# A change to a kernel

A Trainium2 kernel in Tile. Each change is traced through the code before it is run; then its result is given, and at the end why.

## The inputs

From the reference program:

~~~python
kernel_name = 'mk_seq_preln_d1_jaxref_r4_56402a'
_drawn_inputs = setup_inputs
def setup_inputs(seed: int=0):
    np.random.seed(seed)
    _w = jnp.asarray
    def _L0_attn_setup():
        import jax, jax.numpy as jnp
        import numpy as np
        EMBED_DIM = 512
        NUM_HEADS = 32
        HEAD_DIM = EMBED_DIM // NUM_HEADS
        BATCH = 2
        SEQ_LEN = 512
        key = jax.random.key(seed)
        ks = jax.random.split(key, 5)
        scale = 1.0 / np.sqrt(EMBED_DIM)
        x = jax.random.normal(ks[0], (BATCH, SEQ_LEN, EMBED_DIM), dtype=jnp.float32)
        Wq = jax.random.normal(ks[1], (EMBED_DIM, EMBED_DIM), dtype=jnp.float32) * scale
        Wk = jax.random.normal(ks[2], (EMBED_DIM, EMBED_DIM), dtype=jnp.float32) * scale
        Wv = jax.random.normal(ks[3], (EMBED_DIM, EMBED_DIM), dtype=jnp.float32) * scale
        Wo = jax.random.normal(ks[4], (EMBED_DIM, EMBED_DIM), dtype=jnp.float32) * scale
        return {'x': x, 'Wq': Wq, 'Wk': Wk, 'Wv': Wv, 'Wo': Wo}
    _L0_attn_in = _L0_attn_setup()
    def _L0_ffn_setup():
        import jax, jax.numpy as jnp
        import numpy as np
        HIDDEN = 512
        INTER = 1376
        LUT_SIZE = 16
        def _ghost_linear(x, idx, lut):
            w = lut[idx]
            return jnp.einsum('bsh,oh->bso', x, w)
        key = jax.random.key(seed)
        k_x, k_lut, k_g, k_u, k_d = jax.random.split(key, 5)
        x = jax.random.normal(k_x, (2, 1024, HIDDEN), dtype=jnp.float32)
        lut = jax.random.normal(k_lut, (LUT_SIZE,), dtype=jnp.float32) * 0.02
        gate_idx = jax.random.randint(k_g, (INTER, HIDDEN), 0, LUT_SIZE, dtype=jnp.int32)
        up_idx = jax.random.randint(k_u, (INTER, HIDDEN), 0, LUT_SIZE, dtype=jnp.int32)
        down_idx = jax.random.randint(k_d, (HIDDEN, INTER), 0, LUT_SIZE, dtype=jnp.int32)
        return {'x': x, 'lut': lut, 'gate_idx': gate_idx, 'up_idx': up_idx, 'down_idx': down_idx}
    _L0_ffn_in = _L0_ffn_setup()
    _d = {'L0_attn_x': _L0_attn_in['x'], 'L0_attn_Wq': _L0_attn_in['Wq'], 'L0_attn_Wk': _L0_attn_in['Wk'], 'L0_attn_Wv': _L0_attn_in['Wv'], 'L0_attn_Wo': _L0_attn_in['Wo'], 'L0_ffn_lut': _L0_ffn_in['lut'], 'L0_ffn_gate_idx': _L0_ffn_in['gate_idx'], 'L0_ffn_up_idx': _L0_ffn_in['up_idx'], 'L0_ffn_down_idx': _L0_ffn_in['down_idx']}
    _x0 = _d['L0_attn_x']
    _d['L0_attn_x'] = jax.random.normal(jax.random.fold_in(jax.random.key(seed), 1), (2, 2048, 512), dtype=_x0.dtype)
    del _x0
    return _d
def setup_inputs(seed=0):
    import zlib
    import numpy as np
    out = dict(_drawn_inputs(seed))
    spreads = {}
    factors = {}
    for name, (base, spread) in spreads.items():
        noise = np.random.default_rng([zlib.crc32(name.encode()), seed]).standard_normal(out[name].shape)
        drawn = base * np.exp(spread * noise) if base else spread * noise
        out[name] = jnp.asarray(drawn.astype(out[name].dtype))
    for name, factor in factors.items():
        out[name] = (out[name] * factor).astype(out[name].dtype)
    return out
~~~

## The kernel

This version passes the check below. Parts that the changes do not touch are left out, as marked.

~~~python
from contextlib import ExitStack
import concourse.bass as bass
import concourse.tile as tile
from concourse import mybir
from concourse._compat import with_exitstack
from concourse.masks import make_identity
F32 = mybir.dt.float32
BF16 = mybir.dt.bfloat16
I32 = mybir.dt.int32
I16 = mybir.dt.int16
AF = mybir.ActivationFunctionType
ALU = mybir.AluOpType
AX = mybir.AxisListType
ENG = mybir.EngineType
PSUM = bass.MemoryType.PSUM
DRAM = bass.MemoryType.DRAM
P = 128
H = 256
EPS = 1e-5
QK_SCALE = 0.25
@with_exitstack
def tile_attn_ffn(
# ... lines 23 to 34 left out
):
    nc = tc.nc
    B, S, E = x.shape
    KB = E // P
    NLUT = lut.shape[1]
    INTER = down_idx.shape[0]
    J = 4
    CH = J * P
    NCH = B * S // CH
    CPB = S // CH
    NBLK = NCH * J
    NPR = NCH // 2
    FT = [(f, min(P, INTER - f)) for f in range(0, INTER, P)]
    NFT = len(FT)
    NPAIR = NFT // 2
    assert E == 512 and NLUT == 16 and S % CH == 0 and NFT == 2 * NPAIR + 1
    assert B == 2 and NCH == 8
    Q = 32
# ... lines 53 to 56 left out
    )
    const = ctx.enter_context(tc.tile_pool(name="const", bufs=1))
    small = ctx.enter_context(tc.tile_pool(name="small", bufs=3))
    wdp = ctx.enter_context(tc.tile_pool(name="wdp", bufs=1))
    dram = ctx.enter_context(tc.tile_pool(name="dram", bufs=1, space=DRAM))
    ident = const.tile([P, P], F32, tag="ident", name="ident")
    lut_sb = const.tile([P, NLUT], F32, tag="lut", name="lut_sb")
    lut_x = const.tile([P, NLUT // 2], I32, tag="lutx", name="lut_x")
    eps_sb = const.tile([P, 1], F32, tag="eps", name="eps_sb")
    lut_i = lut_sb.bitcast(I32)
    wd = wdp.tile([P, NFT, E], F32, tag="wd", name="wd")
    nd = dram.tile([NCH, P, KB, J, P], F32, tag="nd", name="nd")
    xnd = dram.tile([NCH, P, KB, J, P], F32, tag="xnd", name="xnd")
    hd = dram.tile([NCH, NFT, P, CH], F32, tag="hd", name="hd")
    keep = tc.alloc_tile_pool(name="keep", bufs=1)
    def room(tag, name):
        return keep.tile([P, J, E], F32, tag=tag, name=name)
    wgu = tc.alloc_tile_pool(name="wgu", bufs=1)
    sums = tc.alloc_tile_pool(name="sums", bufs=10)
    gub = tc.alloc_tile_pool(name="gub", bufs=1, side="right")
    xnp = tc.alloc_tile_pool(name="xnp", bufs=1, side="right")
    def sub(dest, a, b):
        nc.vector.tensor_tensor(dest, a, b, ALU.subtract)
    def add(dest, a, b):
        nc.vector.tensor_tensor(dest, a, b, ALU.add)
    class Norm:
        def __init__(self, c, name, back=None):
            self.name, self.back = f"{name}{c}", back
            if back:
                self.std, self.mean = back.rstd, back.nmr
            self.rstd = const.tile([P, J], F32, tag=f"rstd_{self.name}", name=f"rstd_{self.name}")
            self.nmr = const.tile([P, J], F32, tag=f"nmr_{self.name}", name=f"nmr_{self.name}")
            self.minus, self.scale = -1.0, 1.0
        def stats(self, j, block):
            if j == 0:
                self.mv = small.tile([P, J, 2], F32, tag="mv", name=f"mv_{self.name}")
                self.r0 = small.tile([P, J], F32, tag="r0", name=f"r0_{self.name}")
                self.q = small.tile([P, J], F32, tag="q", name=f"q_{self.name}")
            st = small.tile([P, 6], F32, tag="st", name=f"st_{self.name}_{j}")
            nc.vector.bn_stats(st, block)
            nc.vector.bn_aggr(self.mv[:, j, :], st)
        def sums(self, j, total, block):
            if j == 0:
                self.mv = small.tile([P, J, 2], F32, tag="mv", name=f"mv_{self.name}")
                self.r0 = small.tile([P, J], F32, tag="r0", name=f"r0_{self.name}")
                self.q = small.tile([P, J], F32, tag="q", name=f"q_{self.name}")
            mean, var = self.mv[:, j, 0:1], self.mv[:, j, 1:2]
            junk = xnp.tile([P, E], BF16, tag="junk", name=f"junk_{self.name}_{j}", bufs=1)
            nc.scalar.mul(mean, total, -1.0 / E)
            nc.scalar.activation(junk, block, AF.Square, bias=mean, accum_out=var)
            self.minus, self.scale = 1.0, 1.0 / E
        def sqrt(self, a, b):
            nc.scalar.activation(self.r0[:, a:b], self.mv[:, a:b, 1], AF.Sqrt, bias=eps_sb, scale=self.scale)
        def first(self, block):
            self.xn = xnp.tile([P, KB, 2, P], F32, tag="xn", name=f"xn_{self.name}_0", bufs=2)
            x = block.rearrange("p (i e) -> p i e", i=KB)
            half = KB // 2
            self.rest(0, 1, lambda: nc.vector.tensor_scalar(
                self.xn[:, half:, 0, :], x[:, half:, :], self.mv[:, 0, 0:1], self.rstd[:, 0:1],
                ALU.subtract, ALU.mult,
            ))
            nc.scalar.activation(
                self.xn[:, :half, 0, :], x[:, :half, :], AF.Identity,
                bias=self.nmr[:, 0:1], scale=self.rstd[:, 0:1],
            )
        def rest(self, a, b, between=lambda: None):
            r0, q = self.r0[:, a:b], self.q[:, a:b]
            mean, var = self.mv[:, a:b, 0], self.mv[:, a:b, 1]
            rstd, nmr = self.rstd[:, a:b], self.nmr[:, a:b]
            stt = nc.vector.scalar_tensor_tensor
            nc.vector.reciprocal(r0, r0)
            if self.scale != 1.0:
                nc.vector.tensor_scalar_mul(var, var, self.scale)
            stt(q, var, EPS, r0, ALU.add, ALU.mult)
            stt(q, q, -0.5, r0, ALU.mult, ALU.mult)
            stt(rstd, q, 1.5, r0, ALU.add, ALU.mult)
            between()
            stt(nmr, mean, self.minus, rstd, ALU.mult, ALU.mult)
            if self.back:
                nc.vector.reciprocal(self.std[:, a:b], rstd)
                nc.vector.tensor_scalar_mul(self.mean[:, a:b], mean, -self.minus)
        def pair(self, j, block, quarters=False):
            if j % 2 == 0:
                self.xn = xnp.tile([P, KB, 2, P], F32, tag="xn", name=f"xn_{self.name}_{j}", bufs=2)
            to = self.xn[:, :, j % 2, :]
            if quarters:
                to = to.rearrange("p i (m a) -> p m i a", a=Q)
                block = block.rearrange("p (m i a) -> p m i a", i=KB, a=Q)
            else:
                block = block.rearrange("p (i e) -> p i e", i=KB)
            self.normed(j, block, to)
            return self.xn
        def store(self, j, dest):
            if j % 2:
                nc.scalar.dma_start(dest[:, :, j - 1 : j + 1, :], self.xn)
        def undone(self, j, xn, to):
            nc.scalar.activation(
                to.rearrange("p (m i a) -> p i m a", i=KB, a=Q),
                xn.rearrange("p i (m a) -> p i m a", a=Q), AF.Identity,
                bias=self.mean[:, j : j + 1], scale=self.std[:, j : j + 1],
            )
        def normed(self, j, block, to):
            nc.scalar.activation(
                to, block, AF.Identity, bias=self.nmr[:, j : j + 1],
                scale=self.rstd[:, j : j + 1],
            )
    class Job:
        def __init__(self, name, rows, cols, load, dest, after, gate):
            self.name, self.rows, self.cols = name, rows, cols
            self.load, self.dest, self.after, self.gate = load, dest, after, gate
        def fetch(self, queue=nc.gpsimd):
            self.idx = gub.tile([P, 512], I32, tag="idx", name=f"idx_{self.name}", bufs=2)[
                : self.rows, : self.cols
            ]
            self.load(queue, self.idx)
        def cast(self):
            self.b3 = self.bits("b3", 2)
            nc.scalar.copy(self.b3, self.idx)
        def bits(self, tag, bufs):
            t = gub.tile([P, 512], I16, tag=tag, name=f"{tag}_{self.name}", bufs=bufs)
            return t[: self.rows, : self.cols]
        def ops(self):
            rows, f, idx, b3 = self.rows, self.cols / 1024, self.idx, self.b3
            vec = nc.vector
            w = self.dest()
            b1, b2 = self.bits("b1", 1), self.bits("b2", 1)
            vec.tensor_scalar(b1, b3, 2, None, ALU.bitwise_and)
            vec.tensor_scalar(b2, b3, 4, None, ALU.bitwise_and)
            yield 0.2 + 0.54 * f
            vec.tensor_scalar(idx, idx, 31, 31, ALU.logical_shift_left, ALU.arith_shift_right)
            yield 0.1 + 0.55 * f
            vec.tensor_scalar(b3, b3, 8, None, ALU.bitwise_and)
            yield 0.1 + 0.27 * f
            masks = [None, b1, b2, b3]
            def pick(level, at, dest):
                if level == 1:
                    k = at // 2
                    vec.tensor_scalar(
                        dest.bitcast(I32), idx, lut_x[:rows, k : k + 1],
                        lut_i[:rows, at : at + 1], ALU.bitwise_and, ALU.bitwise_xor,
                    )
                    yield 0.2 + 0.55 * f
                    return
                yield from pick(level - 1, at, dest)
                half = 1 << (level - 1)
                t = gub.tile(
                    [P, 512], F32, tag="pick", name=f"{self.name}_{level}_{at}", bufs=3
                )[:rows, : self.cols]
                yield from pick(level - 1, at + half, t)
                vec.copy_predicated(dest, masks[level - 1], t)
                yield 0.1 + 1.17 * f
            yield from pick(4, 0, w)
            yield from self.after()
    gw, gu = {}, {}
    l2a, l2b = {}, {}
    passed = [0]
    def gate_job(f):
        f0, rows = FT[f]
        n = KB * rows
        def load(queue, idx):
            queue.dma_start(idx, gate_idx[:, KB * f0 : KB * f0 + n])
        def dest():
            t = wgu.tile([P, KB, P], F32, tag="wg", name=f"wg_{f}", bufs=3)
            gw[f] = t.rearrange("p k r -> p (k r)")[:, :n]
            return gw[f]
        def after():
            gw[f] = gw[f].rearrange("p (k r) -> p k r", k=KB)
            if f % 2 and f > 1:
                t = wgu.tile([P, 4, P], F32, tag="l", name=f"l_{f}", bufs=1)
                a11, a12 = gw[f - 1][:, 2, :], gw[f - 1][:, 3, :]
                a21, a22 = gw[f][:, 2, :], gw[f][:, 3, :]
                s1, s2, s3, s4 = (t[:, q, :] for q in range(4))
                for op, d, u, v in (
                    (add, s1, a21, a22), (sub, s2, s1, a11), (sub, s3, a11, a21), (sub, s4, a12, s2)
                ):
                    op(d, u, v)
                    yield 0.25
                l2a[f // 2] = {"22": a22, "S1": s1, "S2": s2, "S3": s3, "S4": s4}
        return Job(f"g{f}", P, n, load, dest, after, lambda: f < 3 + passed[0])
    def up_job(f):
        f0, rows = FT[f]
        n = KB * rows
        up = []
        def load(queue, idx):
            queue.dma_start(idx, up_idx[:, KB * f0 : KB * f0 + n])
        def dest():
            t = wgu.tile([P, KB, P], F32, tag="wu", name=f"wu_{f}", bufs=2)
            up.append(t.rearrange("p k r -> p (k r)")[:, :n])
            return up[0]
        def after():
            g, u = gw[f], up[0].rearrange("p (k r) -> p k r", k=KB)
            t = wgu.tile([P, 3, 2, P], F32, tag="s", name=f"s_{f}", bufs=2)
            a11, a12, a21, a22 = g[:, 0:2, :], g[:, 2:4, :], u[:, 0:2, :], u[:, 2:4, :]
            s1, s2, s4 = (t[:, q, :, :rows] for q in range(3))
            for op, d, v, w in (
                (add, s1, a21, a22), (sub, s2, s1, a11), (sub, a21, a11, a21), (sub, s4, a12, s2)
            ):
                op(d, v, w)
                yield 0.42
            gu[f] = {"11": a11, "12": a12, "S3": a21, "22": a22, "S1": s1, "S2": s2, "S4": s4}
            if f == NFT - 1:
                t = wgu.tile([P, 4, P], F32, tag="l", name=f"l_{f}", bufs=1)
                both, minus = t[:, 0, :rows], t[:, 1, :rows]
                add(both, a12[:, 0, :], a12[:, 1, :])
                nc.vector.tensor_scalar_mul(minus, a12[:, 0, :], -1.0)
                yield 0.42
                gu[f]["both"], gu[f]["minus"] = both, minus
        return Job(f"u{f}", P, n, load, dest, after, lambda: f < 2 + passed[0])
    def down_job(i):
        f0, rows = FT[i]
        return Job(
            f"wd{i}", rows, E, lambda queue, idx: queue.dma_start(idx, down_idx[f0 : f0 + rows, :]),
            lambda: wd[:rows, i, :], lambda: iter(()), lambda: True,
        )
    jobs = [job(f) for f in range(2) for job in (gate_job, up_job)]
    jobs += [down_job(i) for i in range(6)]
    for f in range(2, NFT - 1, 2):
        jobs += [gate_job(f), up_job(f), gate_job(f + 1), up_job(f + 1), down_job(5 + f // 2)]
    jobs += [gate_job(NFT - 1), up_job(NFT - 1), down_job(NFT - 1)]
    assert len(jobs) == 3 * NFT
    def looked_up():
        for i, job in enumerate(jobs):
            while not job.gate():
                yield None
            if i == 0:
                job.cast()
            for k, cost in enumerate(job.ops()):
                yield cost
                if k == 9 and i + 1 < len(jobs):
                    jobs[i + 1].cast()
            if i + 2 < len(jobs):
                jobs[i + 2].fetch()
    lookup = looked_up()
    owed = [0.0]
    def pump(us):
        owed[0] = min(owed[0] + us, 2 * us + 1.0)
        while owed[0] > 0:
            cost = next(lookup, None)
            if cost is None:
                return
            owed[0] -= cost
# ... lines 298 to 300 left out
    nc.sync.dma_start(xc[1], xr[1])
    nc.sync.dma_start(lut_sb, lut.to_broadcast([P, NLUT]))
    for c in range(2, 4):
        nc.sync.dma_start(xc[c], xr[c])
    jobs[0].fetch(nc.sync)
    for c in range(4, NCH):
        nc.sync.dma_start(xc[c], xr[c])
    jobs[1].fetch(nc.sync)
    def load_weight(src, tag, name):
        t = room(tag, name)
        nc.sync.dma_start(t, src.rearrange("(k p) f -> p k f", p=P))
        return t
    nc.gpsimd.memset(eps_sb, EPS)
    make_identity(nc, ident)
    nc.scalar.activation(small.tile([P, 1], F32, tag="warm", name="warm"), eps_sb, AF.Sqrt)
    pps = tc.alloc_tile_pool(name="pps", bufs=1, space=PSUM)
    def bank(name):
        return pps.tile([P, E], F32, tag="ps", name=name, bufs=8)
    idle = bank("idle")
    for i in range(3):
        nc.tensor.matmul(
            idle.rearrange("p (k r) -> p k r", k=KB), ident,
            ident.unsqueeze(1).to_broadcast([P, KB, P]), start=True, stop=True,
        )
    ln1 = [Norm(c, "a") for c in range(NCH)]
    ln2 = [Norm(c, "f", back=ln1[c]) for c in range(NCH)]
    gp = {}
    STORED = 3
# ... lines 329 to 341 left out
    class Operand(dict):
        def __init__(self, name, todo):
            self.name, self.todo = name, [lambda op=op: op() for op in todo]
        def new(self, tag):
            self[tag] = sums.tile([P, 2, H], F32, tag="e", name=f"{tag}_{self.name}")
            return self[tag]
    def left(t, name, order=("S2", "S4", "S1")):
        a11, a21 = t[:, 0:2, :H], t[:, 0:2, H:]
        a12, a22 = t[:, 2:4, :H], t[:, 2:4, H:]
        def s3():
            for tag in order:
                o.new(tag)
            sub(a21, a11, a21)
            o.update({"11": a11, "12": a12, "22": a22, "S3": a21})
# ... lines 356 to 363 left out
        def t3():
            for tag in order:
                o.new(tag)
            sub(b12, b22, b12)
            o.update({"11": b11, "21": b21, "22": b22, "T3": b12})
# ... lines 369 to 374 left out
    def gram_out(b):
        gs[b] = room(f"sq{b}", f"g_{b}")
        for i in range(KB):
            nc.scalar.copy(gs[b][:, i, i * P :], gp[b][i][:, i * P :])
    def gram_mirror(b):
        g, copies = gs[b], []
        for m in range(1, KB):
            ps = bank(f"gt_{b}_{m}")
            for i in range(m):
                nc.tensor.transpose(
                    ps[:, i * P : (i + 1) * P], g[:, i, m * P : (m + 1) * P], ident
                )
            copies.append(lambda d=g[:, m, : m * P], u=ps[:, : m * P]: nc.scalar.copy(d, u))
        return copies
    def stats1(c, *js):
        for j in js:
            ln1[c].stats(j, xc[c][:, j, :])
# ... lines 392 to 405 left out
    def second(a):
        stats1(1, a, a + 1)
        ln1[1].sqrt(a, a + 2)
        ln1[1].rest(a, a + 2)
    second(0)
    lut_pairs = lut_i.rearrange("p (k two) -> p k two", two=2)
    ahead = []
    to_store = [divmod(k, J) for k in range(STORED * J)]
    def n_stored():
        c, j = to_store.pop(0)
        t = sums.tile([P, E], F32, tag="e", name=f"n_{c}_{j}")
        ln1[c].normed(j, xc[c][:, j, :], t)
        nc.scalar.dma_start(nd[c][:, :, j, :], t.rearrange("p (i e) -> p i e", i=KB))
    for c in range(1, NCH):
        for j in range(J):
# ... lines 421 to 433 left out
            elif ahead and c > STORED + 2:
                for op in ahead[:4]:
                    op()
                del ahead[:4]
            else:
                pump(1.9)
            if c == 1 and j == 1:
                nc.vector.tensor_tensor(
                    lut_x, lut_pairs[:, :, 0], lut_pairs[:, :, 1], ALU.bitwise_xor
                )
            if c == CPB and j == 1:
                gram_out(0)
            if c == CPB + 1 and j == 3:
                wk_sb = load_weight(wk, "a0", "wk_sb")
                wq_sb = load_weight(wq, "a1", "wq_sb")
                wk_ops = right(wk_sb, "wk")
                ahead += wk_ops.todo
            if c == CPB and j == 3:
                copies = gram_mirror(0)
            if c == CPB + 1 and j == 1:
                for copy in copies:
                    copy()
                g_ops = [left(gs[0], "g_0")]
                ahead += g_ops[0].todo
    class Square:
        def __init__(self, a, b, dest, name):
            self.a, self.b, self.name = a, b, name
            self.c11, self.c12 = dest[:, 0:2, :H], dest[:, 0:2, H:]
            self.c21, self.c22 = dest[:, 2:4, :H], dest[:, 2:4, H:]
        def mm(self, ps, a, b, first):
            for m in range(2):
                for k in range(2):
                    nc.tensor.matmul(
                        ps[:, m, :], self.a[a][:, k, m * P : (m + 1) * P], self.b[b][:, k, :],
                        start=first and m == k == 0, stop=k == 1,
                        skip_group_check=not (first and m == 0),
                    )
        def view(self, tag):
            return bank(f"{tag}_{self.name}").rearrange("p (m h) -> p m h", m=2)
        def a1(self):
            self.u = self.view("ea")
            self.mm(self.u, "11", "11", True)
            nc.scalar.copy(self.c11, self.u)
        def c1(self):
            self.v = self.view("ec")
            self.mm(self.v, "S3", "T3", True)
            nc.scalar.copy(self.c22, self.v)
        def a2(self):
            self.mm(self.u, "S2", "T2", False)
            nc.scalar.copy(self.c21, self.u)
        def b1(self):
            w = self.view("eb")
            self.mm(w, "12", "21", True)
            add(self.c11, w, self.c11)
        def c2(self):
            self.mm(self.v, "22", "T4", False)
            add(self.c21, self.v, self.c21)
        def a3(self):
            self.mm(self.u, "S1", "T1", False)
            add(self.c22, self.u, self.c22)
        def a4(self):
            self.mm(self.u, "S4", "22", False)
            nc.scalar.copy(self.c12, self.u)
    before = [None]
    def square(a, b, dest, name, beside, rate=(0.7,) * 7):
        u = Square(a, b, dest, name)
        last, before[0] = before[0], u
        stages = [u.a1, u.c1, last.a4 if last else lambda: None, u.a2, u.b1, u.c2, u.a3]
        for i, stage in enumerate(stages):
            stage()
            for op in beside.get(i, ()):
                op()
            pump(rate[i])
    class Softmax:
        def __init__(self, a, name):
            self.a, self.name = a, name
            def cols(tag):
                return small.tile([P, KB], F32, tag=tag, name=f"{tag}_{name}")
            self.mx, self.nb, self.sum, self.inv = (cols(t) for t in ("mx", "nb", "sum", "inv"))
        def exp(self, h):
            r = slice(2 * h, 2 * h + 2)
            nc.vector.reduce_max(self.mx[:, r], self.a[:, r, :], axis=AX.X)
            nc.vector.tensor_scalar_mul(self.nb[:, r], self.mx[:, r], -QK_SCALE)
            for m in range(2 * h, 2 * h + 2):
                nc.scalar.activation(
                    self.a[:, m, :], self.a[:, m, :], AF.Exp, bias=self.nb[:, m : m + 1],
                    scale=QK_SCALE, accum_out=self.sum[:, m : m + 1],
                )
        def end(self, h):
            r = slice(2 * h, 2 * h + 2)
            nc.vector.reciprocal(self.inv[:, r], self.sum[:, r])
            for m in range(2 * h, 2 * h + 2):
                nc.scalar.activation(
                    self.a[:, m, :], self.a[:, m, :], AF.Copy, scale=self.inv[:, m : m + 1]
                )
# ... lines 529 to 574 left out
    def block(k):
        return xc[k // J][:, k % J, :]
    def reload(t, rows, queue):
        rows = rows.rearrange("(t b) i j e -> i b t (j e)", b=Q)
        t = t.rearrange("p t (j e) -> p t (j e)", e=P)
        for i in range(KB):
            queue.dma_start(t[i * Q : (i + 1) * Q], rows[i])
        return t.rearrange("p t (j m a) -> p j m t a", j=J, a=Q)
    def turn(to, t):
        nc.vector.transpose(to.rearrange("p m (t b) -> p m t b", b=Q), t)
    N_AT = ("a0", "a1", "a0", "a1", "a2", "a3", "a1", "a3")
    def n_load(c):
        nls[c] = reload(room(N_AT[c], f"nl_{c}"), nd[c], nc.sync)
    def n_turned(k):
        if k < NBLK:
            nTs[k] = sums.tile([P, KB, P], F32, tag="e", name=f"nT_{k}")
            turn(nTs[k], nls[k // J][:, k % J])
    def y_product(k):
        ys[k] = bank(f"y_{k}")
        m = m_sb[k // (J * CPB)]
        for i in range(KB):
            nc.tensor.matmul(
                ys[k], nTs[k][:, i, :], m[:, i, :], start=(i == 0), stop=(i == KB - 1)
            )
    def added(k):
        c, j = divmod(k, J)
        total = small.tile([P, 1], F32, tag="total", name=f"total_{k}")
        nc.vector.scalar_tensor_tensor(
            block(k), ys[k], 1.0, block(k), ALU.mult, ALU.add, accum_out=total
        )
        ln2[c].sums(j, total, block(k))
        if j == J - 1:
            ln2[c].sqrt(0, J)
    def f_normed(k):
        c, j = divmod(k, J)
        ln2[c].pair(j, block(k), quarters=True)
        ln2[c].store(j, xnd[c])
    def f_place(k):
        c, j = divmod(k, J)
        if j == 0:
            xb[c] = room(f"x{c - 1}" if c else "a0", f"xb_{c}")
        return xb[c][:, :, j * P : (j + 1) * P]
    def f_load(c):
        fls[c] = reload(room(f"x{c}", f"fl_{c}"), xnd[c], nc.gpsimd)
    def f_turned(k):
        turn(f_place(k), fls[k // J][:, k % J])
    def f_sums(p):
        r = {}
        def half(tag, h):
            if tag not in r:
                r[tag] = halves.get(tag)
                if r[tag] is None:
                    r[tag] = halves[tag] = room(tag, f"xT_{tag}")
            return r[tag][:, 2 * h : 2 * h + 2, :]
        t1, t2, t4 = (half(*at) for at in SUMS_AT[p])
# ... lines 630 to 641 left out
    SUMS_AT = [
# ... lines 643 to 647 left out
    LAG = 16
    def side(k):
# ... lines 650 to 659 left out
        if 0 <= k - LAG - 2 * J < 4:
            next(f_pairs[0])
    f_pairs = {p: f_sums(p) for p in range(NPR)}
    m_sb = [room(f"sq{b}", f"m_{b}") for b in range(B)]
    square(wv_ops, t1_ops[0], m_sb[0], "m_0", {4: t1_ops[1].todo[:2], 5: t1_ops[1].todo[2:]})
    square(wv_ops, t1_ops[1], m_sb[1], "m_1", {
        0: [lambda: n_load(0)], 4: [lambda: n_turned(0)],
    })
    for k in range(NBLK):
# ... lines 669 to 671 left out
        if k == 0:
            before[0].a4()
            n_turned(1)
            n_load(1)
        else:
            if k % J == 3 and k // J + 2 < NCH:
                n_load(k // J + 2)
            side(k)
        pump(1.6 if k < LAG else 1.0)
    pps.release()
    sums.release()
    ffn = tc.alloc_tile_pool(name="ffn", bufs=1, reuse_waits="tile")
    fps = tc.alloc_tile_pool(name="fps", bufs=1, space=PSUM, reuse_waits="tile")
    def psum(tag, name):
        return fps.tile([P, E], F32, tag=tag, name=name, bufs=1 if tag in "xy" else 2)
    def l2_sums(g):
        x11, x21 = xb[4 * g][:, 2, :], xb[4 * g][:, 3, :]
        x12, x22 = xb[4 * g + 2][:, 2, :], xb[4 * g + 2][:, 3, :]
        t = x2p.tile([P, 3, CH], F32, tag=f"l{g}", name=f"l2b_{g}")
        t1, t2, t4 = (t[:, q, :] for q in range(3))
        l2b[g] = {"11": x11, "21": x21, "22": x22, "T1": t1, "T2": t2, "T3": x12, "T4": t4}
        return [
            lambda: sub(t1, x12, x11), lambda: sub(t2, x22, t1),
            lambda: sub(x12, x22, x12), lambda: sub(t4, x21, t2),
        ]
    def mm(ps, pairs, first):
        for i, (lhsT, rhs) in enumerate(pairs):
            nc.tensor.matmul(
                ps, lhsT, rhs, start=first and i == 0, stop=i == len(pairs) - 1,
                skip_group_check=not first,
            )
    two = {}
    class GateUp:
        def __init__(self, f, p):
            self.f, self.p, self.rows = f, p, FT[f][1]
            self.name = f"{f}_{p}"
            self.role = 2 * (f % 2) + p % 2 if 1 < f < NFT - 1 else None
        def pairs(self, a, b):
            return [(gu[self.f][a][:, kk, :], xs[self.p][b][:, kk, :]) for kk in range(2)]
        def view(self, tag):
            return psum(tag, f"{tag}_g_{self.name}")[: self.rows, :]
        def temp(self, tag, bufs=1):
            t = ffn.tile([P, CH], F32, tag=tag, name=f"{tag}_{self.name}", bufs=bufs)
            return t[: self.rows, :]
        def store(self, h, c):
            nc.sync.dma_start(hd[c, self.f, : self.rows, :], h)
        def a1(self):
            self.a = self.view("a")
            mm(self.a, self.pairs("11", "11"), True)
            self.p1 = self.temp("p1")
            nc.scalar.copy(self.p1, self.a)
        def c1(self):
            self.c = self.view("c")
            mm(self.c, self.pairs("S3", "T3"), True)
            self.p7 = self.temp("p7")
            nc.scalar.copy(self.p7, self.c)
        def a2(self):
            mm(self.a, self.pairs("S2", "T2"), False)
            self.u2 = self.temp("u2")
            nc.scalar.copy(self.u2, self.a)
        def c2(self):
            mm(self.c, self.pairs("22", "T4"), False)
            add(self.u2, self.c, self.u2)
        def pair(self, a, b):
            return [(l2a[self.f // 2][a], l2b[self.p // 2][b])]
        def kept(self, tag):
            return x2p.tile([P, CH], F32, tag=f"{tag}{self.p // 2}", name=f"{tag}_{self.name}")
        def extra1(self):
            if self.role == 1:
                mm(two["x"], self.pair("S2", "T2"), False)
                two["r6", self.p // 2] = r6 = self.kept("r6")
                nc.scalar.copy(r6, two["x"])
            elif self.role == 2:
                two["y"] = self.view("y")
                mm(two["y"], self.pair("S3", "T3"), True)
                r5 = two["r5", self.p // 2]
                add(r5, two["y"], r5)
        def extra2(self):
            if self.role == 1:
                mm(two["x"], self.pair("S1", "T1"), False)
                two["r5", self.p // 2] = r5 = self.kept("r5")
                nc.scalar.copy(r5, two["x"])
        def b(self):
            self.h0 = h0 = self.temp("h0", 2)
            g = self.p // 2
            if self.role is None:
                b = self.view("b")
                if self.f == NFT - 1 and self.p % 2:
                    x22, t3 = l2b[g]["22"], l2b[g]["T3"]
                    w = gu[self.f]
                    mm(b, [(w["both"], x22), (w["minus"], t3)], True)
                else:
                    mm(b, self.pairs("12", "21"), True)
                add(h0, b, self.p1)
            elif self.role == 0:
                two["x"] = self.view("x")
                mm(two["x"], [(gw[self.f][:, 2, :], l2b[g]["11"])], True)
                b = self.view("b")
                mm(b, [(gw[self.f][:, 3, :], l2b[g]["21"])], True)
                add(h0, two["x"], self.p1)
                add(h0, b, h0)
            elif self.role == 1:
                mm(two["x"], self.pair("S4", "22"), False)
                add(h0, two["x"], self.p1)
            elif self.role == 2:
                mm(two["y"], self.pair("22", "T4"), False)
                add(h0, two["r6", g], self.p1)
                add(h0, two["y"], h0)
            else:
                add(h0, two["r5", g], self.p1)
            nc.scalar.activation(h0, h0, AF.Silu)
        def a3(self):
            mm(self.a, self.pairs("S1", "T1"), False)
            self.c22 = self.temp("c22")
            add(self.c22, self.a, self.p7)
        def first(self):
            nc.vector.tensor_tensor(self.h0, self.h0, self.u2, ALU.mult)
            self.store(self.h0, 2 * self.p)
        def a4(self):
            mm(self.a, self.pairs("S4", "22"), False)
            self.h1 = self.temp("h1", 2)
            nc.scalar.activation(self.h1, self.a, AF.Silu)
        def end(self):
            nc.vector.tensor_tensor(self.h1, self.h1, self.c22, ALU.mult)
            self.store(self.h1, 2 * self.p + 1)
    class Line:
        def __init__(self, between):
            self.last, self.between = None, between
        def run(self, u, final=False):
            u.a1()
            self.between()
# ... lines 803 to 805 left out
            last, self.last = self.last, u
            if last is not None:
                last.a4()
                self.between()
# ... lines 810 to 812 left out
            u.c2()
            if last is not None:
                last.end()
            self.between()
            one, two = (u.a3, u.b) if final else (u.b, u.a3)
            one()
            self.between()
            two()
            u.first()
            self.between()
        def flush(self):
            self.last.a4()
            self.last.end()
            self.last = None
    todo = []
    def between():
        if todo:
            todo.pop(0)()
            pump(0.3)
        else:
            pump(1.0)
    def late(i, turned=(), pair=None):
        def ops():
            if i < 8:
                side(NBLK + i)
            for k in turned:
                f_turned(k)
            if pair is not None:
                next(f_pairs[pair])
        todo.append(ops)
# ... lines 843 to 849 left out
    hps = {}
    def down_sums(pool):
        ops = []
        for i in range(NPAIR):
            t = pool.tile([P, 3, H], F32, tag=f"t{i}", name=f"dT_{i}")
            t1, t2, t4 = (t[:, q, :] for q in range(3))
            b11, b12 = wd[:, 2 * i, :H], wd[:, 2 * i, H:]
            b21, b22 = wd[:, 2 * i + 1, :H], wd[:, 2 * i + 1, H:]
            wd_ops.append(
                {"11": b11, "T3": b12, "21": b21, "22": b22, "T1": t1, "T2": t2, "T4": t4}
            )
            ops += [
                lambda v=(t1, b12, b11): sub(*v), lambda v=(t2, b22, t1): sub(*v),
                lambda v=(b12, b22, b12): sub(*v), lambda v=(t4, b21, t2): sub(*v),
            ]
        return ops
    class Hidden:
        ROOMS = [("a0", "x0", "a1"), ("a2", "a3", "x3")]
        def __init__(self, c):
            self.c = c
            self.tiles = []
            for i in range(NPAIR):
                h = hps[c % 2].tile([P, 2, CH], F32, tag=f"h{i}", name=f"h_{c}_{i}")
                nc.sync.dma_start(h, hd[c, 2 * i : 2 * i + 2].rearrange("o p t -> p o t"))
                self.tiles.append(h)
        def rest_of(self):
            c, rows = self.c, FT[NFT - 1][1]
            self.hr = hps[c % 2].tile([P, CH], F32, tag="hr", name=f"hr_{c}")[:rows]
            nc.sync.dma_start(self.hr, hd[c, NFT - 1, :rows, :])
        def sums(self):
            c, rows = self.c, FT[NFT - 1][1]
            places = []
            for tag in self.ROOMS[c % 2]:
                t = room(tag, f"hs_{c}_{tag}").rearrange("p j (q h) -> p (j q) h", h=H)
                places += [t[:, 0:3, :], t[:, 3:6, :]]
            self.pairs, ops = [], []
            for h, s in zip(self.tiles, places):
                a11, a21 = h[:, 0, :H], h[:, 0, H:]
                a12, a22 = h[:, 1, :H], h[:, 1, H:]
                s1, s2, s4 = (s[:, q, :] for q in range(3))
                self.pairs.append(
                    {"11": a11, "12": a12, "S3": a21, "22": a22, "S1": s1, "S2": s2, "S4": s4}
                )
                ops += [
                    lambda v=(s1, a21, a22): add(*v), lambda v=(s2, s1, a11): sub(*v),
                    lambda v=(a21, a11, a21): sub(*v), lambda v=(s4, a12, s2): sub(*v),
                ]
            h, s = self.hr, places[NPAIR][:rows, 0, :]
            self.rest = {"1": h[:, :H], "2": h[:, H:], "12": s}
            ops.append(lambda v=(s, h[:, :H], h[:, H:]): sub(*v))
            return ops
    class Down:
        def __init__(self, h, jj):
            self.h, self.c, self.jj, self.name = h, h.c, jj, f"{h.c}_{jj}"
            self.r = []
            if h.c % 2 == 0 and jj == 0:
                for q in range(2):
                    rows_in[q] = room(f"x{1 + q}", f"r_{h.c}_{q}")
            if not normed_in:
                normed_in.append(room("sq0", "xn_back"))
            self.n = [normed_in[0][:, 2 * jj + i, :] for i in range(2)]
            self.n = [t.rearrange("p (i e) -> p i e", i=KB) for t in self.n]
            for i, j in enumerate((jj, 2 + jj)):
                nc.sync.dma_start(self.n[i], xnd[h.c][:, :, j, :])
                self.r.append(rows_in[h.c % 2][:, 2 * jj + i, :])
        def rows(self):
            for i, j in enumerate((self.jj, 2 + self.jj)):
                ln2[self.c].undone(j, self.n[i], self.r[i])
        def at(self, a):
            return a[:, self.jj * P : (self.jj + 1) * P]
        def pairs(self, a, b):
            return [(self.at(self.h.pairs[i][a]), wd_ops[i][b]) for i in range(NPAIR)]
        def rest(self, a, b):
            rows = FT[NFT - 1][1]
            w = wd[:rows, NFT - 1, :]
            return [(self.at(self.h.rest[a]), w[:, :H] if b == "1" else w[:, H:])]
        def view(self, tag):
            return psum(tag, f"{tag}_d_{self.name}")[:, :H]
        def temp(self, tag):
            return dtp.tile([P, H], F32, tag="dt", name=f"{tag}_d_{self.name}")
        def onto(self, r, e, v):
            q = self.r[r][:, e * H : (e + 1) * H]
            add(q, q, v)
        def store_half(self, e):
            o, r = outr[self.c][:, self.jj, :], self.r[0]
            if self.c < NCH - 1 or self.jj == 0:
                if e:
                    nc.sync.dma_start(o, r)
            else:
                nc.sync.dma_start(o[:, e * H : (e + 1) * H], r[:, e * H : (e + 1) * H])
        def a1(self):
            self.a = self.view("a")
            mm(self.a, self.pairs("11", "11"), True)
            p1 = self.temp("p1")
            nc.scalar.copy(p1, self.a)
            self.onto(0, 0, p1)
        def c1(self):
            self.cc = self.view("c")
            mm(self.cc, self.pairs("S3", "T3"), True)
            p7 = self.temp("p7")
            nc.scalar.copy(p7, self.cc)
            self.onto(1, 1, p7)
        def a2(self):
            mm(self.a, self.pairs("S2", "T2"), False)
            u2 = self.temp("u2")
            nc.scalar.copy(u2, self.a)
            self.onto(1, 0, u2)
        def c2(self):
            mm(self.cc, self.pairs("22", "T4") + self.rest("2", "1"), False)
            self.onto(1, 0, self.cc)
        def b(self):
            b = self.view("b")
            mm(b, self.pairs("12", "21") + self.rest("1", "1"), True)
            self.onto(0, 0, b)
            self.store_half(0)
        def a3(self):
            mm(self.a, self.pairs("S1", "T1") + self.rest("2", "2"), False)
            self.onto(1, 1, self.a)
            nc.sync.dma_start(outr[self.c][:, 2 + self.jj, :], self.r[1])
        def a4(self):
            mm(self.a, self.pairs("S4", "22") + self.rest("12", "2"), False)
            self.onto(0, 1, self.a)
            self.store_half(1)
        def first(self):
            pass
        extra1 = extra2 = first
        def end(self):
            pass
    rows_in, normed_in = {}, []
    def by_two(ops):
        return [
            lambda v=ops[i : i + 2]: [op() for op in v] for i in range(0, len(ops), 2)
        ]
    units = [(0, 0), (1, 0), (0, 1), (0, 2), (0, 3), (1, 1), (1, 2), (1, 3)]
    units += [(f, p) for f in range(2, NFT) for p in range(NPR)]
    line = Line(between)
    for f, p in units:
        while f not in gu or 1 < f < NFT - 1 and p and f // 2 not in l2a:
            next(lookup)
        assert p in xs
        if f == NFT - 1 and p == 0:
            assert not todo and next(lookup, None) is None
            x2p.release()
            gub.release()
            for name in ("hp0", "dT"):
                hps[name] = tc.alloc_tile_pool(
                    name=name, bufs=1, side="right", reuse_waits="tile"
                )
            hps[0] = hps["hp0"]
            h = Hidden(0)
            todo += by_two(down_sums(hps["dT"]))
        if f == NFT - 1 and p == 1:
            h.rest_of()
            todo += by_two(h.sums())
        if f == NFT - 1 and p == 3:
            units = [Down(h, 0)]
        line.run(GateUp(f, p), final=(f, p) == (NFT - 1, NPR - 1))
        if p == NPR - 1:
            passed[0] = f + 1
        if (f, p) == (1, 1):
            xnp.release()
            x2p = tc.alloc_tile_pool(name="x2p", bufs=1, side="right", reuse_waits="tile")
        if f == 1 and p % 2:
            todo += l2_sums(p // 2)
    for op in todo:
        op()
    todo.clear()
    dtp = hps["dt"] = None
    for c in range(NCH):
        nxt = None
        for jj in range(2):
            if c == 0 and jj == 0:
                units[0].rows()
                line.flush()
                ffn.release()
                wgu.release()
                hps[1] = tc.alloc_tile_pool(name="hp1", bufs=1, reuse_waits="tile")
                dtp = tc.alloc_tile_pool(name="dt", bufs=6, reuse_waits="tile")
# ... lines 1028 to 1031 left out
            if jj == 0:
                units.append(Down(h, 1))
            elif nxt is not None:
                units.append(Down(nxt, 0))
                todo += by_two(nxt.sums())
            line.run(u, final=nxt is None and jj == 1)
            if units:
                units[0].rows()
        for op in todo:
            op()
        todo.clear()
        h = nxt
    line.flush()
    for pool in (dtp, hps[1], keep, hps["dT"], hps["hp0"]):
        pool.release()
    fps.release()
_ORDER = ["x", "wq", "wk", "wvT", "wo", "lut", "gate_idx", "up_idx", "down_idx"]
def _by_blocks(idx):
    import numpy as np
    blocks = []
    for f in range(0, idx.shape[0], P):
        b = idx[f : f + P]
        blocks.append(b.reshape(b.shape[0], -1, P).transpose(2, 1, 0).reshape(P, -1))
    return np.ascontiguousarray(np.concatenate(blocks, axis=1))
def kernel(**inputs):
# ... lines 1057 to 1073 left out
    for name in _ORDER:
        v = np.ascontiguousarray(given[name])
        arrays[f"in_{name}_dram"] = v
        args.append(
            nc.dram_tensor(
# ... lines 1079 to 1081 left out
    out = nc.dram_tensor("out_0_dram", a["L0_attn_x"].shape, F32, kind="ExternalOutput").ap()
# ... lines 1083 to 1087 left out
~~~

## The check

Each version is built for the chip and then run in the instruction-level simulator with its race detector on. The run must end, and the outputs must be finite and agree with the reference within bounds. A version can fail by a data race, a semaphore race, a deadlock, NaN or inf, wrong values, a read of memory that it has not written, or a refusal by the build. The simulator fills memory that was never written with NaN and refuses most reads of bytes that still belong to an earlier tile. Tile gives a tile its slot at its first write; tiles of one tag take their slots in the order in which the code first writes them, while other ready work may be reordered; a deadlock over slots is found when the kernel is built. The race detector takes semaphore waits and drains, with what follows from them, as order. Queue order serves between TensorE's matmuls and transposes, except in the row-tile case below; on another engine it does not order a compute instruction's write after an earlier compute instruction's read, whatever the distance. It also counts as data races, when nothing orders them, two engines on one PSUM bank and 32-partition quadrant, reads included; two matmuls from different row tiles of one tiling mode into one bank and quadrant; and two Pool instructions in which different Q7 cores both read or both write the same 16 partitions, the cores being counted from each operand's start partition. A wait on an engine's compute instruction covers its earlier compute instructions. Most reads of SBUF or PSUM bytes last written under another tensor's name are refused, padding included.

## Change 1, to the kernel above

~~~diff
--- before.py
+++ after.py
@@ -63,6 +63,8 @@
     lut_sb = const.tile([P, NLUT], F32, tag="lut", name="lut_sb")
     lut_x = const.tile([P, NLUT // 2], I32, tag="lutx", name="lut_x")
     eps_sb = const.tile([P, 1], F32, tag="eps", name="eps_sb")
+    lut_h = const.tile([P, NLUT, 2], F32, tag="luth", name="lut_h")
+    lut_d = const.tile([P, NLUT // 2, 2], F32, tag="lutd", name="lut_d")
     lut_i = lut_sb.bitcast(I32)
     wd = wdp.tile([P, NFT, E], F32, tag="wd", name="wd")
     nd = dram.tile([NCH, P, KB, J, P], F32, tag="nd", name="nd")
@@ -161,6 +163,7 @@
                 scale=self.rstd[:, j : j + 1],
             )
     class Job:
+        scalar = False
         def __init__(self, name, rows, cols, load, dest, after, gate):
             self.name, self.rows, self.cols = name, rows, cols
             self.load, self.dest, self.after, self.gate = load, dest, after, gate
@@ -176,6 +179,54 @@
             t = gub.tile([P, 512], I16, tag=tag, name=f"{tag}_{self.name}", bufs=bufs)
             return t[: self.rows, : self.cols]
         def ops(self):
+            return self.shared_ops() if self.scalar else self.vector_ops()
+        def shared_ops(self):
+            rows, f, b3 = self.rows, self.cols / 1024, self.b3
+            vec = nc.vector
+            w = self.dest()
+            b0, b1, b2 = self.bits("b0", 1), self.bits("b1", 1), self.bits("b2", 1)
+            def by_bit0(at, dest):
+                d = dest.bitcast(I16).rearrange("p (c h) -> p c h", h=2)
+                for h in range(2):
+                    nc.scalar.activation(
+                        d[:, :, h], b0, AF.Identity, bias=lut_h[:rows, at, h : h + 1],
+                        scale=lut_d[:rows, at // 2, h : h + 1],
+                    )
+            def temp(tag, bufs=1):
+                t = gub.tile([P, 512], F32, tag=tag, name=f"{tag}_{self.name}", bufs=bufs)
+                return t[:rows, : self.cols]
+            def both(mask, dest, t):
+                vec.copy_predicated(dest, mask, t)
+                return 0.15 + 1.17 * f
+            vec.tensor_scalar(b0, b3, 1, None, ALU.bitwise_and)
+            vec.tensor_scalar(b1, b3, 2, None, ALU.bitwise_and)
+            by_bit0(0, w)
+            t0 = temp("k1", 2)
+            by_bit0(2, t0)
+            yield 0.54
+            vec.tensor_scalar(b2, b3, 4, None, ALU.bitwise_and)
+            vec.tensor_scalar(b3, b3, 8, None, ALU.bitwise_and)
+            t4, t6 = temp("k2"), temp("k1", 2)
+            by_bit0(4, t4)
+            by_bit0(6, t6)
+            yield 0.54
+            t8 = temp("k3")
+            by_bit0(8, t8)
+            yield both(b1, w, t0)
+            t10 = temp("k1", 2)
+            by_bit0(10, t10)
+            yield both(b1, t4, t6)
+            yield both(b2, w, t4)
+            t12 = temp("k2")
+            by_bit0(12, t12)
+            t14 = temp("k1", 2)
+            by_bit0(14, t14)
+            yield both(b1, t8, t10)
+            yield both(b1, t12, t14)
+            yield both(b2, t8, t12)
+            yield both(b3, w, t8)
+            yield from self.after()
+        def vector_ops(self):
             rows, f, idx, b3 = self.rows, self.cols / 1024, self.idx, self.b3
             vec = nc.vector
             w = self.dest()
@@ -200,7 +251,8 @@
                 yield from pick(level - 1, at, dest)
                 half = 1 << (level - 1)
                 t = gub.tile(
-                    [P, 512], F32, tag="pick", name=f"{self.name}_{level}_{at}", bufs=3
+                    [P, 512], F32, tag="k" + str(level - 1), name=f"{self.name}_{level}_{at}",
+                    bufs=2 if level == 2 else 1,
                 )[:rows, : self.cols]
                 yield from pick(level - 1, at + half, t)
                 vec.copy_predicated(dest, masks[level - 1], t)
@@ -210,6 +262,7 @@
     gw, gu = {}, {}
     l2a, l2b = {}, {}
     passed = [0]
+    ended = [0]
     def gate_job(f):
         f0, rows = FT[f]
         n = KB * rows
@@ -261,19 +314,22 @@
                 nc.vector.tensor_scalar_mul(minus, a12[:, 0, :], -1.0)
                 yield 0.42
                 gu[f]["both"], gu[f]["minus"] = both, minus
-        return Job(f"u{f}", P, n, load, dest, after, lambda: f < 2 + passed[0])
+        return Job(f"u{f}", P, n, load, dest, after, lambda: f < 2 + ended[0])
     def down_job(i):
         f0, rows = FT[i]
         return Job(
             f"wd{i}", rows, E, lambda queue, idx: queue.dma_start(idx, down_idx[f0 : f0 + rows, :]),
             lambda: wd[:rows, i, :], lambda: iter(()), lambda: True,
         )
+    SHARED = 6
     jobs = [job(f) for f in range(2) for job in (gate_job, up_job)]
     jobs += [down_job(i) for i in range(6)]
     for f in range(2, NFT - 1, 2):
         jobs += [gate_job(f), up_job(f), gate_job(f + 1), up_job(f + 1), down_job(5 + f // 2)]
     jobs += [gate_job(NFT - 1), up_job(NFT - 1), down_job(NFT - 1)]
     assert len(jobs) == 3 * NFT
+    for job in jobs[SHARED:]:
+        job.scalar = True
     def looked_up():
         for i, job in enumerate(jobs):
             while not job.gate():
@@ -282,7 +338,7 @@
                 job.cast()
             for k, cost in enumerate(job.ops()):
                 yield cost
-                if k == 9 and i + 1 < len(jobs):
+                if k == (5 if job.scalar else 9) and i + 1 < len(jobs):
                     jobs[i + 1].cast()
             if i + 2 < len(jobs):
                 jobs[i + 2].fetch()
@@ -441,6 +497,11 @@
                 nc.vector.tensor_tensor(
                     lut_x, lut_pairs[:, :, 0], lut_pairs[:, :, 1], ALU.bitwise_xor
                 )
+                nc.vector.tensor_copy(
+                    lut_h, lut_sb.bitcast(I16).rearrange("p (e h) -> p e h", h=2)
+                )
+                by_two = lut_h.rearrange("p (k two) h -> p k two h", two=2)
+                sub(lut_d, by_two[:, :, 1, :], by_two[:, :, 0, :])
             if c == CPB and j == 1:
                 gram_out(0)
             if c == CPB + 1 and j == 3:
@@ -789,6 +850,8 @@
             self.store(self.h0, 2 * self.p)
         def a4(self):
             mm(self.a, self.pairs("S4", "22"), False)
+            if self.p == NPR - 1:
+                ended[0] = self.f + 1
             self.h1 = self.temp("h1", 2)
             nc.scalar.activation(self.h1, self.a, AF.Silu)
         def end(self):
~~~

### Trace

1. Hunks in order.
 - `const` gains `lut_h` (tag luth, [P,16,2] F32, 128 B) and `lut_d` (lutd, [P,8,2], 64 B).
 - `Job` gains `scalar = False`. `ops` dispatches to `shared_ops` (new tag b0; tags k1 bufs 2, k2 and k3 bufs 1) or `vector_ops`.
 - The "pick" tag becomes k1/k2/k3.
 - `ended` is added, and the up gate reads it.
 - `SHARED = 6` marks jobs 6 onward as scalar, and the next job's cast moves to k == 5.
 - `lut_h` and `lut_d` are filled at c == 1, j == 1.
 - `a4` sets `ended`.

2. Filling the tables. `tensor_copy(lut_h, lut_sb.bitcast(I16)...)` turns 32 int16 halves per partition into floats, all exact. `sub(lut_d, by_two[:, :, 1, :], by_two[:, :, 0, :])` has shapes [P,8,2], and differences reach at most 65535, exact in fp32. Could the name `by_two` harm the later `def by_two(ops)`? That def executes after this loop and before its first call, so it rebinds the name in time.

3. First read of the tables. No pump runs before c == 1, j == 1, and those just after it only drive early jobs. Jobs 0 to 5 are vector jobs costing about 0.47 + 0.375 + 0.235 + 8 × 0.475 + 7 × 0.685 = 9.7 each at 512 columns. Job 6 thus needs about 58 units, with a pump there adding 1.9. The fill is traced far earlier, and Tile orders the ScalarE reads after the VectorE writes.

4. The arithmetic of `by_bit0`. The output is `scale * b0 + bias`, b0 being 0 or 1 (`bitwise_and` with 1). For at = 6, h = 1, b0 = 1: bias is lut_h[6,1], scale is lut_d[3,1] = lut_h[7,1] − lut_h[6,1], so the sum is lut_h[7,1], an exact integer within int16. The Trainium skill's ScalarE page says the affine is one fused multiply-add in fp32 and that identity is in every table set, so the low half cannot lose bits and no table switch is added. Low and high halves go back to h = 0 and h = 1, the order in which they were read.

5. Legality. ScalarE reads int16 from SBUF and writes int16 at a 4-byte step; the start for h = 1 is 2 bytes in, a multiple of the element size. Scale and bias are [rows,1] fp32 in SBUF. The narrow-write hazard concerns PSUM only. The last group has 96 rows of INTER, so its columns are 384: `w` is [:, :384], the bitcast gives 768 halves, and `"p (c h)"` gives 384 × 2, matching b0. The existing cast already makes ScalarE write int16.

6. The selection tree. w = entries 0/1, t0 = 2/3, merged by b1; t4 with t6 by b1; w with t4 by b2; t8 with t10 and t12 with t14 by b1; t8 with t12 by b2; w with t8 by b3. This is the sixteen-way tree. `b3` is overwritten with bit 8 only after b0, b1 and b2 have been taken from it. Correct.

7. Slots in `shared_ops`. k1 (two slots) holds t0, t6, t10, t14. t10's first write follows `both(b1, w, t0)`, and t14's follows `both(b1, t4, t6)`. k2: t12 follows `both(b2, w, t4)`. k3: the next job's t8 follows this job's `both(b3, w, t8)`. Every needed release depends on an instruction earlier in the code. b0 has one slot: its next write waits for ScalarE reads that themselves wait only on older slots.

8. Slots in `vector_ops`. Level 4 holds one k3 tile, level 3 uses k2 twice in sequence, level 2 uses k1 four times. Level 1 returns before the tile call, so no tag k0 arises. The bufs agree with `shared_ops`.

9. Casts. `shared_ops` yields k = 0 to 8 before `after()`, so k == 5 is always reached. jobs[i+1] was fetched when job i−1 ended, and b3 has two slots. idx of job i is read by its cast, before jobs[i+2] claims that slot.

10. The gate: can `while f not in gu ...: next(lookup)` spin for ever? u_f needs ended ≥ f − 1, set by a4 of (f−2, 3), which runs inside the next unit. For (2,0): a4 of (0,3) runs in (1,1), so ended = 1 and then 2 < 3. For f = 10: ended = 9 is set inside (9,0). In general `line.run` of (f−1,0) precedes (f,0). It closes. l2a for even f also gets through, since g(f+1) needs passed ≥ f − 1.

11. `assert not todo and next(lookup, None) is None` at (10,0). After (9,0)'s a4 only u10 (about 7) and wd10 (6.2) can remain if wd9 and g10 are done. The visible `between` calls give at least 5 per unit, so units 9 give nearly 20. Earlier, u9, wd9 and g10 cost about 20 against a similar budget in units 8, and a small spill still fits. Each shared job costs 6.2 against 9.7, so the lookup runs earlier than before despite the later gate. Part of `run` is left out.

12. Tag l, one slot. Faster jobs could trace g_f's `s1` before `extra1` of (f−2, 2) reads S3 from the old l tile. Does this cycle? That read depends on the old l, l2b and PSUM, not on the new tile; other ready VectorE work can be scheduled past the waiting write. No cycle in the dependences.

13. Space in the GateUp phase:
 - const 512 + 64 + 32 + 32 + 1024 + 192 = 1856; small 10 × 96 = 960; wd 22528.
 - keep 14 × 8192 = 114688; wgu 18432; ffn 16384.
 - gub 4096 + 2048 + 3072 + 8192 = 17408; x2p 12288 + 8192 = 20480.

 The sum is 212736, against about 212,800. Later, hp0 (22528) plus dT (15360) is 37888, the same as gub plus x2p now, so the earlier kernel already reached this peak less 192 B. The first phase, with sums 20480 and xnp 9216, is 205568. It fits with about 100 B spare unless left-out lines allocate more small tiles.

14. Weighing. Values, slots, gates and order close. The riskiest new access is ScalarE's half-word write into `w`, later merged by `copy_predicated`; the exact integers of step 4 and Tile's tracked dependence close it. The residual risks are the thin space margin and the tag l ordering. The forecast is a pass.

Verdict before the run: it passes the check (chance of passing: 79 in 100).

### Result

The version deadlocked.

~~~text
DeadlockException: Deadlock detected!
Tile l_10_4468 (needed by I-4469, InstTensorTensor from kernel.py::83) is waiting for a slot of tag 'l' of pool 'wgu' (bufs=1); all of that tag's slots are held by l_9_4033.
If the tiles on a line above must be live at the same time, raise bufs= for their tag or give some of them another tag.
  line 1146, in kernel: with tile.TileContext(nc) as tc:
~~~

## Trying a fix

The build reports I-4469, a VectorE add at line 83, waiting to write `l_10`, while `l_9` holds the only slot of tag `l`. `up_job(10)` makes `l_10`; `l_9` is last read by `extra1` of unit (9,2), through `S3`. The u10 gate opens in (9,0), when `a4` of (8,3) sets `ended` to 9. Nothing ties it to (9,2). `job.scalar = True` cuts a job's cost from about 9.7 to 6.2, so the add is likely traced before that read; later VectorE adds that free PSUM banks for it then probably queue behind. Step 12 raised this order but dismissed it. A second slot takes 2048 B and only about 100 B are spare. `wg_10` and `wu_10` each leave 128 columns unused, enough for 96. Odd gate jobs likely share the slip and get a trace-order wait too.

~~~diff
--- before.py
+++ after.py
@@ -264,4 +264,6 @@
     passed = [0]
     ended = [0]
+    l_read = [0]
+    flats = {}
     def gate_job(f):
         f0, rows = FT[f]
@@ -271,9 +273,12 @@
         def dest():
             t = wgu.tile([P, KB, P], F32, tag="wg", name=f"wg_{f}", bufs=3)
-            gw[f] = t.rearrange("p k r -> p (k r)")[:, :n]
+            flats["g"] = t.rearrange("p k r -> p (k r)")
+            gw[f] = flats["g"][:, :n]
             return gw[f]
         def after():
             gw[f] = gw[f].rearrange("p (k r) -> p k r", k=KB)
             if f % 2 and f > 1:
+                while f > 3 and l_read[0] < f - 2:
+                    yield None
                 t = wgu.tile([P, 4, P], F32, tag="l", name=f"l_{f}", bufs=1)
                 a11, a12 = gw[f - 1][:, 2, :], gw[f - 1][:, 3, :]
@@ -295,5 +300,6 @@
         def dest():
             t = wgu.tile([P, KB, P], F32, tag="wu", name=f"wu_{f}", bufs=2)
-            up.append(t.rearrange("p k r -> p (k r)")[:, :n])
+            flats["u"] = t.rearrange("p k r -> p (k r)")
+            up.append(flats["u"][:, :n])
             return up[0]
         def after():
@@ -309,6 +315,5 @@
             gu[f] = {"11": a11, "12": a12, "S3": a21, "22": a22, "S1": s1, "S2": s2, "S4": s4}
             if f == NFT - 1:
-                t = wgu.tile([P, 4, P], F32, tag="l", name=f"l_{f}", bufs=1)
-                both, minus = t[:, 0, :rows], t[:, 1, :rows]
+                both, minus = (flats[q][:, n : n + rows] for q in ("g", "u"))
                 add(both, a12[:, 0, :], a12[:, 1, :])
                 nc.vector.tensor_scalar_mul(minus, a12[:, 0, :], -1.0)
@@ -806,4 +811,6 @@
                 two["y"] = self.view("y")
                 mm(two["y"], self.pair("S3", "T3"), True)
+                if self.p == NPR - 2:
+                    l_read[0] = self.f
                 r5 = two["r5", self.p // 2]
                 add(r5, two["y"], r5)
~~~

No `l_10` remains, so u10 claims nothing from tag `l`; its two operands occupy columns 384 to 479 of tiles that live through the units of f = 10. Odd gate jobs claim `l` only after `extra1` of (f-2,2), which precedes the need for `l2a` at (f-1,1), so the spin loop ends. Space is unchanged. The remaining risks are another slot wait hidden behind this one and the thin margin of about 100 B. Chance of passing: 77 in 100.

The patched version passed the check.

The run confirms that with `l_10` gone the build finds no slot deadlock and the values agree; the patched version was not run on a chip. It does not show which VectorE work stood behind the add. The patch cures the fault and keeps the lookup shared between VectorE and ScalarE. The odd-gate wait was not tested alone; where it fires, it gives up lookup work done ahead. "9.7 to 6.2" is for 512 columns; u10 has 384, about 7.9 to 5.2.

## Why change 1 failed

The rule that decides: with `bufs=1`, the first write of the next tile can run only after the last read of the old one. If the code puts that write before that read, the build is saved only if the read can still be scheduled ahead of the write, waiting for nothing queued behind it, and here it was not. It rests on the one slot in the code and on the deadlock found at the build.

Before the change the gate `f < 2 + passed[0]` opened u10 slightly earlier, but its lookup cost about 7.9 at 384 columns. With 5.2, and 1.7 for the four operand sums, the write comes after about 6.9, against about 9 from the visible `between` calls before (9,2), if u10 is next. The call of `extra1` itself, and perhaps more `between` calls, stand in left-out lines of `run`, so the exact place of the read within the unit is not printed.

On a chip. The build stops while the instructions are being ordered, so no program exists and nothing reaches a chip.

The trace in hindsight. Step 12 had the right slot and closed it wrongly: "other ready VectorE work can be scheduled past the waiting write. No cycle in the dependences." It assumed that freedom to reorder would carry all work up to a later reader, and followed only the operands of that read, not the VectorE work between. It also tested only the tiles of the gate jobs; the allocation in `up_job` went unvisited.

Step 11 held the needed numbers: u10 "about 7" against "nearly 20" over the four units of f = 9 puts its last writes before (9,2). The wait that the patched version adds to odd gate jobs replaces pace with an order.

That the space fits, as step 13 counts, agrees with the passing run, which leaves the pools as the change made them.

To carry over. When a change lets a paced producer get further ahead in code order and the producer fills a `bufs=1` tag, count in code order whether the next tile's first write now falls before the last read of the old tile. Do this for every job that allocates the tag, and do not rely on reordering to rescue it.
